# A change to a kernel

A Trainium2 kernel in raw Bass. Each change is traced through the code before it is run; then its result is given, and at the end why.

## The inputs

The reference program's inputs, by name, type and shape:

~~~text
x: float32 [3125, 256]
src: int32 [50000]
dst: int32 [50000]
L0_gnn_W1: float32 [256, 512]
L0_gnn_b1: float32 [512]
L0_gnn_W2: float32 [512, 512]
L0_gnn_b2: float32 [512]
L0_gnn_W3: float32 [512, 512]
L0_gnn_b3: float32 [512]
L0_gnn_Wfc: float32 [512, 256]
L0_gnn_bfc: float32 [256]
L0_ffn_gate_w: float32 [256, 8]
L0_ffn_gate_b: float32 [8]
L0_ffn_w1: float32 [8, 256, 1024]
L0_ffn_b1: float32 [8, 1024]
L0_ffn_w2: float32 [8, 1024, 256]
L0_ffn_b2: float32 [8, 256]
~~~

## The kernel

This version passes the check below. Parts that the changes do not touch are left out, as marked.

~~~python
from contextlib import ExitStack
import numpy as np
import concourse.bass as bass
from concourse import mybir
F32 = mybir.dt.float32
F32R = mybir.dt.float32r
F16 = mybir.dt.float16
I32 = mybir.dt.int32
U32 = mybir.dt.uint32
ALU = mybir.AluOpType
ACT = mybir.ActivationFunctionType
AX = mybir.AxisListType
RMAX = bass.bass_isa.ReduceOp.max
P = 128
N = 3125
D = 256
H = 512
NT = -(-N // P)
# ... lines 19 to 25 stand in the diff
KEYW = 1024
# ... lines 27 to 40 stand in the diff
CUTS = (0, 2, 8, NT)
NPIECE = len(CUTS) - 1
LT = 2
NG = -(-NT // LT)
GN = LT * P
NE = 8
F = 1024
FM = F // P
C = -(-5 * N // (4 * NE))
CE = C + C % 2
SLOTS = NE * C
ROW = D + 2
ST = -(-C // P)
FMAX = float(np.finfo(np.float32).max)
def build(nc, io):
# ... lines 56 to 58 left out
    with ExitStack() as ctx:
        def sb(name, shape, dt):
            return ctx.enter_context(nc.sbuf_tensor(name, shape, dt))
        def sem(name):
            return ctx.enter_context(nc.semaphore(name))
        t = {}
        at_at = -(-nc.sbuf_base // 32) * 32
        t["AT"] = sb("AT", [P, NT, NP], F16)
        work_at = -(-nc.sbuf_base // 32) * 32
        t["work"] = sb("work", [P, 13312], F32)
# ... lines 69 to 71 left out
        t["agg_parts"] = [[over_work(f"agg_{name}_{slot}", word + n * 4 * P, [4, P])
                           for n, name in enumerate(("hi", "lo"))] for slot, word in enumerate((12288, 4608, 8704))]
        t["ident"] = sb("ident", [P, P], F32)
        t["ident16"] = sb("ident16", [P, P], F16)
        for name, shape, dt in (
            ("stats", [P, NT, 6], F32), ("mean_var", [P, NT, 2], F32), ("rstd", [P, NT], F32),
# ... lines 78 to 93 left out
        t["x2_dram"] = nc.dram_tensor("x2_dram", (N, D), F32).ap()
        t["slots_out"] = nc.dram_tensor("slots_out", (SLOTS, D), F32).ap()
# ... lines 96 to 98 left out
        free_words, at = t["AT"][:, :, :].rearrange("p t n -> p (t n)").bitcast(F32), 0
        t["free"] = {}
        for name, words, pattern, sizes in (
            ("x2", NT * D, "p (t d) -> p t d", dict(t=NT)),
            ("wfc", 4 * D, "p (k n) -> p k n", dict(k=4)), ("bfc", D, None, {}),
            ("gate_w", 2 * NE, "p (k e) -> p k e", dict(k=2)), ("gate_b", NE, None, {}),
            ("xnt", 2 * 2 * P, "p (r k m) -> p r k m", dict(r=2, k=2)), ("junk", D, None, {}),
            ("w1_in", 2 * 2 * F, "p (r k f) -> p r k f", dict(r=2, k=2)), ("w2_in", FM * D, "p (k d) -> p k d", dict(k=FM)),
            ("w1_hi_0", 2 * F, "r", [2, F]), ("w1_lo_0", 2 * F, "r", [2, F]), ("w1_hi_1", 2 * F, "r", [2, F]),
            ("w1_lo_1", 2 * F, "r", [2, F]), ("w2_hi", FM * D, "r", [FM, D]), ("w2_lo", FM * D, "r", [FM, D]),
            ("hid_full", 3 * CE, "p (r c) -> p r c", dict(r=3)), ("y_st", ST * D, "p (s d) -> p s d", dict(s=ST)),
            ("b2", NE * D, "p (e d) -> p e d", dict(e=NE)),
# ... lines 111 to 122 left out
        assert at <= NT * NP // 2
        w2_at = at_at + 4 * w2_word
        t["wfc_parts"] = [nc.alloc_sbuf_tensor_at(f"wfc_{name}", [P, 4, D], F32R, offset=w2_at + n * 16 * D)
                          for n, name in enumerate(("hi", "lo"))]
        t["h3t_parts"] = [[nc.alloc_sbuf_tensor_at(f"h3t_{name}_{slot}", [P, 4, P], F32R,
                                                   offset=w2_at + 32 * D + (2 * slot + n) * 16 * P)
                           for n, name in enumerate(("hi", "lo"))] for slot in range(2)]
        assert 8 * D + 16 * P <= 2 * FM * D
        for name in ("tri", "ones"):
            t["free"][name] = t["free"][name].bitcast(F16)
        t["free"]["b1_rows"] = t["free"]["b1_rows"][0:NE * FM, :]
        adjacency(nc, io, t, E, EFULL, EREST)
        convolutions(nc, io, t)
        experts(nc, io, t)
def adjacency(nc, io, t, E, EFULL, EREST):
    with ExitStack() as ctx:
        def sb(name, shape, dt):
            return ctx.enter_context(nc.sbuf_tensor(name, shape, dt))
        def sem(name):
            return ctx.enter_context(nc.semaphore(name))
# ... lines 143 to 152 stand in the diff
        key_f, low_f, win_f = (prep_f[:, n * ET:(n + 1) * ET] for n in range(5, 8))
        o = 8 * ET
        win_ids = prep_f[:, o:o + NW]
        tile_no = prep_f[:, o + NW:o + NW + 8]
        wmin = prep_f[:, o + NW + 8:o + NW + 12]
        wmax = prep_f[:, o + NW + 12:o + NW + 16]
        o += NW + 16
        from_lo = prep_f[:, o:o + NW * ETB].rearrange("p (w b) -> p w b", b=ETB)
        to_hi = prep_f[:, o + NW * ETB:o + 2 * NW * ETB].rearrange("p (w b) -> p w b", b=ETB)
        o += 2 * NW * ETB
        reach = prep_f[:, o:o + 2 * NW * ETB].rearrange("p (w b) -> p w b", b=ETB)
        reach_1 = prep_f[:, o + 2 * NW * ETB:o + 2 * NW * ETB + 2 * NW]
# ... lines 165 to 173 stand in the diff
        root = sb("root", [P, NT], F32)
# ... lines 175 to 182 stand in the diff
        x_blank = sem("x_blank")
        x_in = sem("x_in")
        pool_step = sem("pool_step")
        consts_set = sem("consts_set")
        dve_step = sem("dve_step")
        fields_set = sem("fields_set")
        turned = sem("turned")
        keys_set = sem("keys_set")
        reach_set = sem("reach_set")
        reach_max = sem("reach_max")
        ranges_set = sem("ranges_set")
        oh_ready = sem("oh_ready")
        oh_free = sem("oh_free")
        win_ready = sem("win_ready")
# ... lines 197 to 203 stand in the diff
        @block.sync
        def _(sp):
            sp.wait_ge(edges_blank, 2)
            for name, ints in (("dst", dst_i), ("src", src_i)):
                full = EFULL // P * P
                sp.dma_start(ints[:, 0:full].rearrange("p (b e) -> p b e", e=P),
                             io[name][0:full * P].rearrange("(b p e) -> p b e", p=P, e=P)).then_inc(edges_in, 16)
                sp.dma_start(ints[0:EFULL - full, full:full + P],
                             io[name][full * P:EFULL * P].rearrange("(p e) -> p e", e=P)).then_inc(edges_in, 16)
                sp.dma_start(ints[EFULL - full:EFULL - full + 1, full:full + EREST],
                             io[name][EFULL * P:E].rearrange("(p e) -> p e", p=1)).then_inc(edges_in, 16)
            sp.wait_ge(x_blank, 1)
            sp.dma_start(x_all[:, 0:NT - 1, :],
                         io["x"][0:(NT - 1) * P, :].rearrange("(t p) d -> p t d", p=P)).then_inc(x_in, 16)
            sp.dma_start(x_all[0:LAST, NT - 1, :], io["x"][(NT - 1) * P:N, :]).then_inc(x_in, 16)
        @block.gpsimd
        def _(pool):
            pool.memset(dst_i[:, 3 * P:4 * P], NOWHERE).then_inc(edges_blank, 1)
            pool.memset(src_i[:, 3 * P:4 * P], NOWHERE).then_inc(edges_blank, 1)
            pool.memset(x_all[:, NT - 1, :], 0.0).then_inc(x_blank, 1)
            pool.memset(ident[:, :], 0.0).then_inc(pool_step, 1)
            pool.wait_ge(pool_step, 1)
            pool.affine_select(out=ident[:, :], in_=ident[:, :], compare_op=ALU.not_equal, fill=1.0, base=0,
                               pattern=[[-1, P]], channel_multiplier=1).then_inc(pool_step, 1)
            pool.wait_ge(pool_step, 2)
            pool.tensor_copy(ident16[:, :], ident[:, :]).then_inc(consts_set, 1)
            pool.iota(win_ids, [[1, NW]], base=0, channel_multiplier=0,
                      allow_small_or_imprecise_dtypes=True).then_inc(consts_set, 1)
            pool.iota(tile_no[:, 0:4], [[P, ETB]], base=1, channel_multiplier=1,
                      allow_small_or_imprecise_dtypes=True).then_inc(consts_set, 1)
            pool.iota(tile_no[:, 4:8], [[-P, ETB]], base=ET, channel_multiplier=-1,
                      allow_small_or_imprecise_dtypes=True).then_inc(consts_set, 1)
            pool.iota(iota16, [[1, WCOL]], base=0, channel_multiplier=0,
# ... lines 237 to 255 stand in the diff
            def then(ins):
                done[0] += 1
# ... lines 258 to 277 stand in the diff
                                       ALU.is_ge, ALU.mult))
                dve.scalar_tensor_tensor(out=reach[:, 0:NW, b], in0=win_ids, scalar=wmax[:, b:b + 1],
                                         in1=to_hi[:, :, b], op0=ALU.is_le, op1=ALU.mult)
# ... lines 281 to 300 stand in the diff
            tile = dve.alloc_register("dve_edge_tile")
            range_regs = [dve.alloc_register(f"dve_range_{n}") for n in range(2 * WPT)]
            dve.reg_mov(slot, 0)
# ... lines 304 to 335 stand in the diff
                then(dve.tensor_tensor(newton[:, :], r[:, :], r[:, :], ALU.mult))
                then(dve.scalar_tensor_tensor(out=newton[:, :], in0=newton[:, :], scalar=-0.5, in1=value[:, :],
                                              op0=ALU.mult, op1=ALU.mult))
                then(dve.scalar_tensor_tensor(out=r[:, :], in0=newton[:, :], scalar=1.5, in1=r[:, :],
                                              op0=ALU.add, op1=ALU.mult))
        @block.scalar
        def _(act):
            act.sem_inc(turn_out, 1)
# ... lines 344 to 352 stand in the diff
                act.wait_ge(turn_ready, d * TURNS + i + 1)
                into = AT[:, d:d + 1, :] if isinstance(d, int) else AT[:, bass.ds(d, 1), :]
                act.activation(into[:, :, i * TBLK * P:(i * TBLK + k) * P].rearrange("p a n -> p (a n)"),
                               turn_ps[:, i % 2, 0:k * P], ACT.Copy).then_inc(turn_out, 1)
# ... lines 357 to 364 stand in the diff
                for half in range(2):
                    destinations(pair * 2 + (half + 1), 1 - half)
            for i in range(TURNS):
                turned_out(NT - 1, i)
            act.wait_ge(roots_set, 1)
            act.activation(root[:, :], deg[:, :], ACT.Sqrt).then_inc(roots_set, 1)
# ... lines 371 to 377 stand in the diff
                    pe.wait_ge(keys_set, n)
# ... lines 379 to 408 stand in the diff
                if i == 0:
                    pe.wait_ge(win_out, (d + 1) * WPT)
                pe.wait_ge(turn_out, d * TURNS + max(i - 1, 0) + 1)
                for k in range(min(TBLK, NT - i * TBLK)):
# ... lines 413 to 432 stand in the diff
            return ctx.enter_context(nc.semaphore(name))
        AT, work, ident, ident16 = t["AT"], t["work"], t["ident"], t["ident16"]
        mean_var, rstd, dinv, logits = t["mean_var"], t["rstd"], t["dinv"], t["logits"]
        scale, stats2, mean_var2, var2, root2, rstd2, newton2 = (
            t[name] for name in ("scale", "stats2", "mean_var2", "var2", "root2", "rstd2", "newton2"))
        h_dram, agg_dram = t["h_dram"], t["agg_dram"]
        h_in = work[:, 0:3200].rearrange("p (t f) -> p t f", t=NT)
        parts = [work[:, a:a + 3200].bitcast(F16).rearrange("p (c t f) -> p c t f", c=2, t=NT)
                 for a in (3200, 6400)]
        agg_st = work[:, 9600:9600 + N]
        w_hi, w_lo = t["w_parts"]
        agg_parts = t["agg_parts"]
        bias = work[:, 4096:4096 + H]
        w_in = work[:, 4608:4608 + 2 * H].rearrange("p (k n) -> p k n", k=2)
        agg_in = [work[:, a:a + 4 * GN].rearrange("p (k n) -> p k n", k=4) for a in range(5632, 5632 + 3 * 4 * GN, 4 * GN)]
        y_ring = work[:, 9728:9728 + 2 * H].rearrange("p (r n) -> p r n", r=2)
        h_ring = work[:, 9728 + 2 * H:9728 + 5 * H].rearrange("p (r n) -> p r n", r=3)
# ... lines 450 to 455 left out
        banks = ctx.enter_context(nc.psum_tensor("banks", [P, 8, 512], F32))
# ... lines 457 to 479 left out
        first = [sum(KF[:layer]) for layer in range(4)]
# ... lines 481 to 486 left out
        block = ctx.enter_context(nc.Block())
        @block.sync
        def _(sp):
            stored = 0
            for layer, k in enumerate(KF):
                for j in range(k):
                    n = first[layer] + j
# ... lines 494 to 506 left out
                    else:
                        for i, (a, b) in enumerate(zip(CUTS, CUTS[1:])):
                            if j == 0:
                                for place in range(3):
                                    sp.wait_ge(h_stored[place], 16 * len(range(place, (layer - 1) * NT + b, 3)))
# ... lines 512 to 514 left out
                def load_aggregates(g):
                    nonlocal chunks_in
                    a, b = g * GN, min(N, (g + 1) * GN)
                    while chunks_in < CH and CS[chunks_in] < b:
                        sp.wait_ge(agg_stored[chunks_in], 16 * first[layer + 1])
# ... lines 520 to 522 left out
                for j in range(k):
                    n = first[layer] + j
                    if n == first[layer] + k - 1:
# ... lines 526 to 528 left out
                        for half in range(k // 2):
                            halves = first[layer] // 2 + half
                            if half:
                                sp.wait_ge(w_lo_set, halves)
                            sp.dma_start(w_in, weights[layer][0].rearrange("(k p) n -> p k n", p=P)
                                         [:, 2 * half:2 * half + 2, :]).then_inc(w_landed, 16)
# ... lines 535 to 543 left out
                for g in range(NG + 3):
# ... lines 545 to 548 left out
                    if layer == 2 and g < NG:
                        tiles = range(g * LT, min(NT, (g + 1) * LT))
                        if tiles[-1] == NT - 1:
                            assert len(tiles) == 1
# ... lines 553 to 556 left out
                    if layer == 2 and g == 0:
                        sp.dma_start(wfc, io["L0_gnn_Wfc"].rearrange("(k p) n -> p k n", p=P)).then_inc(heads_landed, 16)
                        sp.dma_start(bfc, io["L0_gnn_bfc"].rearrange("(o n) -> o n", o=1)
                                     .to_broadcast([P, D])).then_inc(heads_landed, 16)
# ... lines 561 to 567 left out
                    if layer == 2 and g == 5:
                        sp.dma_start(z["b2"], io["L0_ffn_b2"].rearrange("(o e) d -> o (e d)", o=1)
                                     .to_broadcast([P, NE * D])).then_inc(t["b_landed"], 16)
# ... lines 571 to 591 left out
        def _(pool):
# ... lines 593 to 597 left out
            for layer, k in enumerate(KF):
# ... lines 599 to 602 left out
                for tile in range(NT if layer < 2 else NT + 3):
# ... lines 604 to 613 left out
                    if layer == 2 and tile >= 3:
# ... lines 615 to 617 left out
                        pool.tensor_tensor(x2[0:m, tile - 3, :], x2[0:m, tile - 3, :], bfc[0:m, :],
                                           ALU.add).then_inc(xb_set, 1)
# ... lines 620 to 623 left out
        def _(dve):
            done = [0]
            def then(ins):
                done[0] += 1
                ins.then_inc(conv_step, 1)
                dve.wait_ge(conv_step, done[0])
# ... lines 630 to 636 left out
            def residual(tile):
# ... lines 638 to 640 left out
                dve.tensor_tensor(x2[0:m, tile, :], banks[0:m, 4 + tile % 2, 0:D], x2[0:m, tile, :],
                                  ALU.add).then_inc(x2_set, 1)
                dve.wait_ge(x2_set, tile + 1)
                then(dve.bn_stats(stats2[0:m, tile, :], x2[0:m, tile, :]))
                then(dve.bn_aggr(mean_var2[0:m, tile, :], stats2[0:m, tile, :]))
                dve.tensor_scalar(var2[0:m, tile:tile + 1], mean_var2[0:m, tile, 1:2], 1e-5, None,
                                  ALU.add).then_inc(var_set, 1)
            def normed(tile):
# ... lines 649 to 654 left out
                then(dve.scalar_tensor_tensor(out=r, in0=a, scalar=1.5, in1=r, op0=ALU.add, op1=ALU.mult))
                dve.tensor_scalar(xn2[0:m, tile, 0:D], x2[0:m, tile, :], mean_var2[0:m, tile, 0:1], r,
# ... lines 657 to 659 left out
            for layer, k in enumerate(KF):
                for j in range(k):
                    n = first[layer] + j
                    for i, (a, b) in enumerate(zip(CUTS, CUTS[1:])):
                        dve.wait_ge(h_landed[i], landed(n, i))
                        if layer == 0:
                            for tile in range(a, b):
                                last = dve.tensor_scalar(h_in[:, tile, :], h_in[:, tile, :], mean_var[:, tile, 0:1],
                                                         rstd[:, tile:tile + 1], ALU.subtract, ALU.mult)
                            last.then_inc(norm_set, 1)
# ... lines 670 to 675 left out
                for half in range(k // 2):
                    halves = first[layer] // 2 + half + 1
                    dve.wait_ge(w_hi_set, halves)
                    dve.tensor_tensor(w_lo[:, 2 * half:2 * half + 2, :], w_in,
                                      w_hi[:, 2 * half:2 * half + 2, :].bitcast(F32), ALU.subtract).then_inc(w_lo_set, 1)
                aggregate_out(first[layer + 1] - 1, layer)
                dve.wait_ge(bias_landed, 16 * (layer + 1))
                for tile in range(NT + 4):
                    if tile < NT:
# ... lines 685 to 689 left out
                        if tile < 2:
                            for c in range(CH):
                                dve.wait_ge(agg_stored[c], 16 * first[layer + 1])
                        dve.scalar_tensor_tensor(out=y_ring[0:m, at % 2, :], in0=banks[0:m, tile % 2, :],
                                                 scalar=dinv[0:m, tile:tile + 1], in1=bias[0:m, :],
                                                 op0=ALU.mult, op1=ALU.add).then_inc(z_out, 1)
                    if layer < 2 and 1 <= tile <= NT:
# ... lines 697 to 699 left out
                        dve.tensor_reduce(peak[0:m, tile - 1:tile], h_ring[0:m, at % 3, :], AX.X,
# ... lines 701 to 716 left out
                if layer < 2:
                    dve.wait_ge(peak_set, (layer + 1) * NT)
                    dve.tensor_reduce(peak_1[:, :], peak[:, :], AX.X, ALU.max).then_inc(peak_row, 1)
                    dve.wait_ge(peak_found, layer + 1)
                    then(dve.tensor_scalar(expo[:, 0:1], peak_all[:, :].bitcast(I32), 23, None,
                                           ALU.logical_shift_right))
                    then(dve.tensor_scalar(expo[:, 1:2], expo[:, 0:1], -1.0, 268.0, ALU.mult, ALU.add))
                    then(dve.tensor_scalar(expo[:, 1:2], expo[:, 1:2], 253.0, None, ALU.min))
                    then(dve.tensor_scalar(expo[:, 2:3], expo[:, 1:2], -1.0, 254.0, ALU.mult, ALU.add))
                    dve.tensor_scalar(scale[:, layer + 1, :].bitcast(I32), expo[:, 1:3], 23, None,
                                      ALU.logical_shift_left).then_inc(scale_set, 1)
            dve.wait_ge(zeros_set, 2)
            for a, b, m in ((0, NT - 1, P), (NT - 1, NT, LAST)):
                dve.wait_ge(logit_ready, NT)
                dve.tensor_tensor(logits[0:m, a:b, :],
                                  banks[0:m, 7, a * NE:b * NE].rearrange("p (t e) -> p t e", e=NE),
                                  gate_b[0:m, :].rearrange("p (o e) -> p o e", o=1).to_broadcast([m, b - a, NE]),
                                  ALU.add).then_inc(conv_step, 1)
        @block.scalar
        def _(act):
# ... lines 737 to 745 left out
            def agg_high(layer, tile):
# ... lines 747 to 750 left out
                if tile < 3 and agg_parts[at % 3] is agg_parts[0]:
                    for c in range(CH):
                        act.wait_ge(agg_stored[c], 16 * first[layer + 1])
# ... lines 754 to 758 left out
            def turned_out(tile):
                m = rows(tile)
                act.wait_ge(h3_turned, tile + 1)
                if tile >= 2:
                    act.wait_ge(o_ready, tile - 1)
                act.activation(h3t_parts[tile % 2][0][:, :, 0:m],
                               banks[:, 2 + tile % 2, :].rearrange("p (k m) -> p k m", k=4)[:, :, 0:m],
                               ACT.Copy).then_inc(h3t_hi_set, 1)
# ... lines 767 to 779 left out
            for layer, k in enumerate(KF):
                if layer:
                    act.wait_ge(scale_set, layer)
                for j in range(k):
                    n = first[layer] + j
# ... lines 785 to 794 left out
                act.wait_ge(parts_set, NPIECE * first[layer + 1])
                for half in range(k // 2):
                    act.wait_ge(w_landed, 16 * (first[layer] // 2 + half + 1))
                    act.activation(w_hi[:, 2 * half:2 * half + 2, :], w_in, ACT.Copy).then_inc(w_hi_set, 1)
                aggregate_out(first[layer + 1] - 1, layer)
                agg_high(layer, 0)
                agg_high(layer, 1)
                for tile in range(NT + 5):
# ... lines 803 to 824 left out
                    if layer == 2:
# ... lines 826 to 828 left out
                        if 0 <= tile - 1 < NT:
                            turned_out(tile - 1)
# ... lines 831 to 835 left out
        def _(pe):
            def turn_h3(tile):
# ... lines 838 to 841 left out
                for kk in range(4):
                    mm = pe.transpose(banks[:, 2 + tile % 2, kk * P:kk * P + m],
                                      h_ring[0:m, (2 * NT + tile) % 3, kk * P:(kk + 1) * P], ident[0:m, 0:m])
                mm.then_inc(h3_turned, 1)
            def head(tile):
# ... lines 847 to 853 left out
                for kk in range(4):
                    for a, b in ((hi, wfc_hi), (hi, wfc_lo), (lo, wfc_hi)):
                        mm = pe.matmul(banks[0:m, 4 + tile % 2, 0:D], a[:, kk, 0:m], b[:, kk, :],
                                       start=(kk == 0 and a is hi and b is wfc_hi), stop=(kk == 3 and a is lo))
                mm.then_inc(o_ready, 1)
            def turn_xn(tile):
# ... lines 860 to 863 left out
                for kk in range(2):
                    mm = pe.transpose(banks[:, 6, (tile % 2) * 2 * P + kk * P:(tile % 2) * 2 * P + kk * P + m],
                                      xn2[0:m, tile, kk * P:(kk + 1) * P], ident[0:m, 0:m])
                mm.then_inc(xn_turned, 1)
            def gate(tile):
                m = rows(tile)
                pe.wait_ge(xnt_set, tile + 1)
                for kk in range(2):
                    mm = pe.matmul(banks[0:m, 7, tile * NE:(tile + 1) * NE], xnt[:, tile % 2, kk, 0:m],
                                   gate_w[:, kk, :], start=(kk == 0), stop=(kk == 1))
                mm.then_inc(logit_ready, 1)
            for layer, k in enumerate(KF):
                for j in range(k):
                    n = first[layer] + j
                    pe.wait_ge(parts_set, NPIECE * n + 1)
                    for c in range(CH):
# ... lines 880 to 882 left out
                        for part in range(2):
                            pe.matmul(banks[:, c, 0:CS[c + 1] - CS[c]], parts[n % 2][:, part, 0, :],
                                      AT[:, 0, CS[c]:CS[c + 1]], start=(part == 0), stop=False)
                    for i in range(NPIECE):
                        if i:
                            pe.wait_ge(parts_set, NPIECE * n + i + 1)
                        with pe.Fori(max(1, CUTS[i]), min(NT - 1, CUTS[i + 1])) as d:
                            for part in range(2):
                                for c in range(CH):
                                    pe.matmul(banks[:, c, 0:CS[c + 1] - CS[c]],
                                              parts[n % 2][:, part, bass.ds(d, 1), :].rearrange("p a f -> p (a f)"),
                                              AT[:, bass.ds(d, 1), CS[c]:CS[c + 1]].rearrange("p a n -> p (a n)"),
                                              start=False, stop=False)
                    for c in range(CH):
                        for part in range(2):
                            mm = pe.matmul(banks[:, c, 0:CS[c + 1] - CS[c]], parts[n % 2][:, part, NT - 1, :],
                                           AT[:, NT - 1, CS[c]:CS[c + 1]], start=False, stop=(part == 1))
                        mm.then_inc(agg_ready, 1)
                pe.wait_ge(agg_out_act, first[layer + 1] * nact)
                pe.wait_ge(agg_out_dve, first[layer + 1] * ndve)
                pe.wait_ge(w_lo_set, first[layer + 1] // 2)
                for tile in range(NT if layer < 2 else NT + 5):
                    if tile < NT:
# ... lines 906 to 911 left out
                        for kk in range(k):
                            for a, b in ((hi, w_hi), (hi, w_lo), (lo, w_hi)):
                                mm = pe.matmul(banks[0:m, tile % 2, :], a[:, kk, 0:m], b[:, kk, :],
                                               start=(kk == 0 and b is w_hi and a is hi),
                                               stop=(kk == k - 1 and a is lo))
                        mm.then_inc(z_ready, 1)
# ... lines 918 to 921 left out
def experts(nc, io, t):
    with ExitStack() as ctx:
        def sem(name):
            return ctx.enter_context(nc.semaphore(name))
        work, ident, logits, z = t["work"], t["ident"], t["logits"], t["free"]
# ... lines 927 to 934 left out
        back = xn2[:, :, 0:D]
        a = 2 * FM * CE + 4 * CE
        xs = [work[:, a + n * ST * ROW:a + (n + 1) * ST * ROW].rearrange("p (s d) -> p s d", s=ST) for n in range(2)]
        after_xn = xn2.rearrange("p t d -> p (t d)")[:, 0:4 * ST * D].rearrange("p (n s d) -> p n s d", n=4, s=ST)
# ... lines 939 to 942 left out
        def small(*shape, dt=F32):
# ... lines 944 to 946 left out
            v = work[:, lo:lo + n]
# ... lines 948 to 950 left out
        top, total, inv, idx8, pos, kept, place, token, target = (small(NT) for _ in range(9))
        hot16 = small(NT * NE // 2).bitcast(F16)
# ... lines 953 to 955 left out
        banks = ctx.enter_context(nc.psum_tensor("expert_banks", [P, 8, 512], F32))
        consts_set, pool_step, gate_step = sem("ffn_consts_set"), sem("ffn_pool_step"), sem("gate_step")
# ... lines 958 to 981 left out
        block = ctx.enter_context(nc.Block())
        @block.sync
        def _(sp):
# ... lines 985 to 1015 left out
            flag = sp.value_load(t["bad_i"][0:1, 0:1], min_val=0, max_val=1)
# ... lines 1017 to 1023 left out
        def _(pool):
# ... lines 1025 to 1027 left out
            pool.iota(e_less, [[0, NT], [1, NE]], base=-NE, channel_multiplier=0,
                      allow_small_or_imprecise_dtypes=True).then_inc(consts_set, 1)
            pool.iota(token, [[P, NT]], base=SLOTS, channel_multiplier=1,
                      allow_small_or_imprecise_dtypes=True).then_inc(consts_set, 1)
            pool.memset(finite[:, :], 0.0).then_inc(consts_set, 1)
            pool.iota(nobody[:, :], [[P, ST]], base=N, channel_multiplier=1,
                      allow_small_or_imprecise_dtypes=True).then_inc(consts_set, 1)
# ... lines 1035 to 1037 left out
            pool.memset(ones, 1.0).then_inc(consts_set, 1)
            pool.wait_ge(pool_step, 2)
            pool.affine_select(out=e_valid[:, NT - 1, :], in_=e_valid[:, NT - 1, :], compare_op=ALU.is_ge, fill=1.0,
                               base=LAST - 1, pattern=[[0, NE]], channel_multiplier=-1).then_inc(consts_set, 1)
            pool.affine_select(out=tri, in_=tri, compare_op=ALU.is_ge, fill=0.0, base=0, pattern=[[1, P]],
                               channel_multiplier=-1).then_inc(consts_set, 1)
            pool.wait_ge(target_set, 4)
            for tile in range(NT):
                m = rows(tile)
                pool.indirect_dma_start(
                    out=slots_in[:, :], out_offset=bass.IndirectOffsetOnAxis(ap=scatter_idx[0:m, tile:tile + 1], axis=0),
# ... lines 1049 to 1052 left out
            def fetch(e):
# ... lines 1054 to 1056 left out
                for s in range(ST):
                    m = slot_rows(s)
                    pool.indirect_dma_start(
                        out=x_rows[0:m, e % 2, s, :], out_offset=None, in_=x2_dram[:, :],
                        in_offset=bass.IndirectOffsetOnAxis(ap=token_idx[0:m, e % 2, s:s + 1], axis=0),
# ... lines 1062 to 1067 left out
            for e in range(NE):
                if e + 1 < NE:
                    fetch(e + 1)
                for s in range(ST):
                    m = slot_rows(s)
                    pool.wait_ge(out_rows_set, ST * e + s + 1)
                    pool.indirect_dma_start(
                        out=io["out"][:, :],
                        out_offset=bass.IndirectOffsetOnAxis(ap=token_idx[0:m, e % 2, s:s + 1], axis=0),
# ... lines 1077 to 1081 left out
            flag = pool.value_load(t["bad_i"][0:1, 0:1], min_val=0, max_val=1)
            with pool.If(flag > 0):
                pool.wait_ge(y_stored, 32 * NE)
                pool.wait_ge(out_rows_out, 16 * ST * NE)
                for tile in range(NT):
                    m = rows(tile)
                    pool.indirect_dma_start(
                        out=back[0:m, tile, :], out_offset=None, in_=slots_out[:, :],
                        in_offset=bass.IndirectOffsetOnAxis(ap=gather_idx[0:m, tile:tile + 1], axis=0),
                    ).then_inc(gathered[tile], 16)
        @block.vector
        def _(dve):
            done = [0]
            def then(ins):
                done[0] += 1
                ins.then_inc(gate_step, 1)
                dve.wait_ge(gate_step, done[0])
# ... lines 1099 to 1108 left out
            dve.wait_ge(consts_set, 7)
            then(dve.tensor_tensor(cand, eq, e_less, ALU.mult))
            then(dve.tensor_reduce(idx8, cand, AX.X, ALU.min))
            dve.tensor_tensor(hot, e_valid, by_expert(idx8), ALU.is_equal).then_inc(hot_set, 1)
# ... lines 1113 to 1124 left out
            dve.tensor_scalar(xn2[:, :, D], token, float(1 - SLOTS), None, ALU.add).then_inc(target_set, 1)
            dve.tensor_copy(xn2[:, :, D + 1], weight[:, :]).then_inc(target_set, 1)
            dve.tensor_scalar(gather_idx[:, :], place, float(SLOTS - 1), None, ALU.min).then_inc(target_set, 1)
# ... lines 1128 to 1140 left out
            def tokens_of(e):
# ... lines 1142 to 1152 left out
                dve.tensor_tensor(token_idx[:, e % 2, :], slot_token[:, :], nobody[:, :], ALU.add).then_inc(token_idx_set, 1)
# ... lines 1154 to 1158 left out
            for e in range(NE):
                for m in range(FM):
# ... lines 1161 to 1164 left out
                    if m < 4:
                        half = slice(m // 2 * FM // 2, (m // 2 + 1) * FM // 2)
                        if m == 0:
                            dve.wait_ge(t["w2_landed"], 16 * (e + 1))
                        if m % 2 == 0:
                            dve.tensor_copy(w2_hi[:, half, :], w2_in[:, half, :]).then_inc(w2_hi_set, 1)
# ... lines 1171 to 1181 left out
                for s in range(ST):
                    m = slot_rows(s)
                    dve.wait_ge(y_ready, e * ST + s + 1)
                    dve.tensor_tensor(y_st[0:m, s, :], banks[0:m, 5 + s % 2, 0:D], b2[0:m, e, :],
                                      ALU.add).then_inc(y_out, 1)
# ... lines 1187 to 1194 left out
                    dve.scalar_tensor_tensor(out=out_rows[0:m, e % 2, s, :], in0=y_st[0:m, s, :],
                                             scalar=xs[e % 2][0:m, s, D + 1:D + 2], in1=x_rows[0:m, e % 2, s, :],
                                             op0=ALU.mult, op1=ALU.add).then_inc(out_rows_set, 1)
# ... lines 1198 to 1202 left out
            dve.tensor_scalar(bad[:, 0:1], finite_1[:, :], -1.0, 1.0, ALU.mult, ALU.add).then_inc(bad_row, 1)
# ... lines 1204 to 1207 left out
            with dve.If(flag > 0):
# ... lines 1209 to 1216 left out
                for tile in range(NT):
# ... lines 1218 to 1229 left out
                    dve.sem_inc(sum_set, 1)
# ... lines 1231 to 1262 left out
        def _(pe):
            pe.wait_ge(t["b_landed"], 32)
            pe.transpose(banks[:, 5, 0:NE * FM], b1_rows, ident[0:NE * FM, 0:NE * FM]).then_inc(b1_turned, 1)
            pe.wait_ge(consts_set, 7)
            pe.wait_ge(hot_set, 1)
            pe.matmul(banks[:, 7, 0:NT * NE], tri, hot16, start=True, stop=False, skip_group_check=True)
            for back_by in range(1, NT):
                mm = pe.matmul(banks[:, 7, back_by * NE:NT * NE], ones, hot16[:, 0:(NT - back_by) * NE],
                               start=False, stop=(back_by == NT - 1), skip_group_check=True)
            mm.then_inc(counted, 1)
            def turn_slots(e):
                pe.wait_ge(xs_landed[e % 2], 32 * (e // 2 + 1))
                for k in range(2):
                    if e:
                        pe.wait_ge(xst_lo_set, 2 * (e - 1) + k + 1)
                    for s in range(ST):
                        m = slot_rows(s)
                        mm = pe.transpose(banks[:, k, s * P:s * P + m], xs[e % 2][0:m, s, k * P:(k + 1) * P],
                                          ident[0:m, 0:m])
                    mm.then_inc(xs_turned, 1)
            turn_slots(0)
            for e in range(NE):
# ... lines 1285 to 1289 left out
                for m in range(FM):
# ... lines 1291 to 1293 left out
                    for k in range(2):
                        for a, b in ((w1_hi, xst_hi), (w1_hi, xst_lo), (w1_lo, xst_hi)):
                            mm = pe.matmul(banks[:, 2 + g % 3, 0:CE], a[:, k, m * P:(m + 1) * P], b[:, k, :],
                                           start=(k == 0 and a is w1_hi and b is xst_hi),
                                           stop=(k == 1 and a is w1_lo))
                    mm.then_inc(hid_ready, 1)
# ... lines 1300 to 1304 left out
                for s in range(ST):
# ... lines 1306 to 1309 left out
                    for k in range(FM):
                        if s == 0:
                            pe.wait_ge(hid_lo_set, e * FM + k + 1)
                        for a, b in ((hid_hi, w2_hi), (hid_hi, w2_lo), (hid_lo, w2_hi)):
                            mm = pe.matmul(banks[0:m, 5 + s % 2, 0:D], a[:, k, s * P:s * P + m], b[:, k, :],
                                           start=(k == 0 and a is hid_hi and b is w2_hi),
                                           stop=(k == FM - 1 and a is hid_lo))
                    mm.then_inc(y_ready, 1)
# ... lines 1318 to 1333 left out
~~~

## The check

Each version is built for the chip and then run in the instruction-level simulator with its race detector on. The run must end, and the outputs must be finite and agree with the reference within bounds. A version can fail by a data race, a semaphore race, a deadlock, NaN or inf, wrong values, a read of memory that it has not written, or a refusal by the build. The simulator fills memory that was never written with NaN and refuses most reads of bytes that still belong to an earlier tile.

## Change 1, to the kernel above

~~~diff
--- before.py
+++ after.py
@@ -19,7 +19,7 @@
 assert NT % 2 == 1
 NP = NT * P
 LAST = N - (NT - 1) * P
-WD = 32
+WD = 16
 NW = NP // WD
 WPT = P // WD
 WCOL = NT * WD
@@ -27,14 +27,13 @@
 ETB = 4
 ET = ETB * P
 NOWHERE = 4095
-GT = 4
-HT = 2
+RING = 8
+WBUF = 4
 OHW = WCOL + P
 TBLK = 4
 TURNS = -(-NT // TBLK)
-PIECES = [range(2 * q, min(2 * q + 2, TURNS)) for q in range(WPT)]
-MAXGROUPS = ET // GT
-MAXSTEPS = 2 * NW * MAXGROUPS
+assert TURNS < WPT
+MAXSTEPS = NW * ET
 KF = (D // P, H // P, H // P)
 CH = 7
 CS = [c * N // CH for c in range(CH + 1)]
@@ -143,10 +142,17 @@
         AT, work, ident, ident16 = t["AT"], t["work"], t["ident"], t["ident16"]
         stats, mean_var, rstd, dinv = t["stats"], t["mean_var"], t["rstd"], t["dinv"]
         counts = work[:, 0:3200].bitcast(F16).rearrange("p (r s d) -> p r s d", r=2, s=NT)
-        row_sums = work[:, 3200:6400].rearrange("p (s d) -> p s d", s=NT)
-        one_hots = work[:, 6400:6400 + GT * OHW // 2].bitcast(F16).rearrange("p (g c) -> p g c", g=GT)
-        x_all = AT[:, :, :].rearrange("p t n -> p (t n)").bitcast(F32)[:, NT * NP // 2 - NT * D:].rearrange(
-            "p (t d) -> p t d", t=NT)
+        o = 3200
+        one_hots = work[:, o:o + RING * OHW // 2].bitcast(F16).rearrange("p (g c) -> p g c", g=RING)
+        o += RING * OHW // 2
+        edges = work[:, o:o + 2 * ET].rearrange("p (t k) -> p t k", k=2)
+        o += 2 * ET
+        iota16 = work[:, o:o + WCOL // 2].bitcast(F16)
+        o += WCOL // 2
+        zero16 = work[:, o:o + WCOL // 2].bitcast(F16)
+        o += WCOL // 2
+        x_all = work[:, o:o + NT * D].rearrange("p (t d) -> p t d", t=NT)
+        assert o + NT * D <= 13312
         prep = AT[:, :, :].rearrange("p t n -> p (t n)").bitcast(I32)
         dst_i, src_i, key_i, low_i, tmp_i = (prep[:, n * ET:(n + 1) * ET] for n in range(5))
         prep_f = AT[:, :, :].rearrange("p t n -> p (t n)").bitcast(F32)
@@ -165,9 +171,6 @@
         reach_all = prep_f[:, o + 2 * NW * ETB + 2 * NW:o + 2 * NW * ETB + 4 * NW]
         lo_f = prep_f[:, o + 2 * NW * ETB + 4 * NW:o + 2 * NW * ETB + 5 * NW]
         n_f = prep_f[:, o + 2 * NW * ETB + 5 * NW:o + 2 * NW * ETB + 6 * NW]
-        n_i = prep[:, o + 2 * NW * ETB + 6 * NW:o + 2 * NW * ETB + 7 * NW]
-        edges = work[:, 8256:8256 + 2 * ET].rearrange("p (t k) -> p t k", k=2)
-        iota16 = work[:, 9280:9280 + WCOL // 2].bitcast(F16)
         win_keys = sb("win_keys", [P, NW], F32)
         ranges = sb("ranges", [P, NW, 2], I32)
         deg = sb("deg", [P, NT], F32)
@@ -175,8 +178,9 @@
         vroot = sb("vroot", [P, NT], F32)
         var = sb("var", [P, NT], F32)
         newton = sb("newton", [P, NT], F32)
-        win_ps = ctx.enter_context(nc.psum_tensor("win_ps", [P, 2, 1024], F32))
+        win_ps = ctx.enter_context(nc.psum_tensor("win_ps", [P, WBUF, 512], F32))
         turn_ps = ctx.enter_context(nc.psum_tensor("turn_ps", [P, 2, TBLK * P], F32))
+        deg_ps = ctx.enter_context(nc.psum_tensor("deg_ps", [P, 512], F32))
         prep_ps = ctx.enter_context(nc.psum_tensor("prep_ps", [P, 512], F32))
         edges_blank = sem("edges_blank")
         edges_in = sem("edges_in")
@@ -197,7 +201,7 @@
         win_out = sem("win_out")
         turn_ready = sem("turn_ready")
         turn_out = sem("turn_out")
-        summed = sem("summed")
+        deg_added = sem("deg_added")
         stats_set = sem("stats_set")
         roots_set = sem("roots_set")
         block = ctx.enter_context(nc.Block())
@@ -237,19 +241,9 @@
                       allow_small_or_imprecise_dtypes=True).then_inc(consts_set, 1)
             pool.iota(win_keys[:, :], [[KEYW, NW]], base=0, channel_multiplier=0,
                       allow_small_or_imprecise_dtypes=True).then_inc(consts_set, 1)
+            pool.memset(zero16, 0.0).then_inc(consts_set, 1)
             pool.wait_ge(reach_set, 1)
             pool.partition_all_reduce(reach_all, reach_1, P, RMAX).then_inc(reach_max, 1)
-            pool.sem_inc(summed, 1)
-            pool.wait_ge(win_out, WPT)
-            pool.tensor_copy(row_sums, counts[:, 0, :, :]).then_inc(summed, 1)
-            def add(i, half):
-                pool.wait_ge(win_out, (i * 2 + half + 2) * WPT)
-                pool.wait_ge(summed, i * 2 + half + 2)
-                pool.tensor_tensor(row_sums, row_sums, counts[:, 1 - half, :, :], ALU.add).then_inc(summed, 1)
-            with pool.Fori(0, NT // 2 - 1) as i:
-                for half in range(2):
-                    add(i, half)
-            add(NT // 2 - 1, 0)
         @block.vector
         def _(dve):
             done = [0]
@@ -258,20 +252,20 @@
                 ins.then_inc(dve_step, 1)
                 dve.wait_ge(dve_step, done[0])
             dve.wait_ge(edges_in, 96)
-            then(dve.tensor_scalar(key_i, dst_i, 5, 10, ALU.logical_shift_right, ALU.logical_shift_left))
-            then(dve.tensor_scalar(tmp_i, src_i, 7, 5, ALU.logical_shift_right, ALU.logical_shift_left))
+            then(dve.tensor_scalar(key_i, dst_i, 4, 10, ALU.logical_shift_right, ALU.logical_shift_left))
+            then(dve.tensor_scalar(tmp_i, src_i, 7, 4, ALU.logical_shift_right, ALU.logical_shift_left))
             then(dve.tensor_tensor(key_i, key_i, tmp_i, ALU.bitwise_or))
             then(dve.tensor_scalar(tmp_i, dst_i, WD - 1, None, ALU.bitwise_and))
             then(dve.tensor_tensor(key_i, key_i, tmp_i, ALU.bitwise_or))
             then(dve.tensor_scalar(low_i, src_i, P - 1, None, ALU.bitwise_and))
-            then(dve.tensor_scalar(tmp_i, dst_i, 5, None, ALU.logical_shift_right))
+            then(dve.tensor_scalar(tmp_i, dst_i, 4, None, ALU.logical_shift_right))
             dve.tensor_copy(key_f, key_i).then_inc(fields_set, 1)
             dve.tensor_copy(low_f, low_i).then_inc(fields_set, 1)
             then(dve.tensor_copy(win_f, tmp_i))
             wins = win_f.rearrange("p (b e) -> p b e", b=ETB)
             then(dve.tensor_reduce(wmin, wins, AX.X, ALU.min))
             then(dve.tensor_reduce(wmax, wins, AX.X, ALU.max))
-            dve.wait_ge(consts_set, 6)
+            dve.wait_ge(consts_set, 7)
             for b in range(ETB):
                 dve.tensor_scalar(to_hi[:, :, b], win_ids, wmin[:, b:b + 1], tile_no[:, b:b + 1], ALU.is_ge, ALU.mult)
                 then(dve.tensor_scalar(from_lo[:, :, b], win_ids, wmin[:, b:b + 1], tile_no[:, 4 + b:5 + b],
@@ -281,20 +275,14 @@
                 then(dve.scalar_tensor_tensor(out=reach[:, NW:2 * NW, b], in0=win_ids, scalar=wmax[:, b:b + 1],
                                               in1=from_lo[:, :, b], op0=ALU.is_le, op1=ALU.mult))
             dve.tensor_reduce(reach_1, reach, AX.X, ALU.max).then_inc(reach_set, 1)
-            dve.wait_ge(x_in, 32)
-            for tile in range(NT):
-                dve.bn_stats(stats[:, tile, :], x_all[:, tile, :]).then_inc(stats_set, 1)
             for n, (field, kept) in enumerate(((key_f, 0), (low_f, 1))):
                 dve.wait_ge(turned, n + 1)
                 dve.tensor_copy(edges[:, :, kept], prep_ps[:, :]).then_inc(keys_set, 1)
             dve.wait_ge(reach_max, 1)
             then(dve.tensor_scalar(lo_f, reach_all[:, NW:2 * NW], -1.0, float(ET), ALU.mult, ALU.add))
             then(dve.tensor_tensor(n_f, reach_all[:, 0:NW], lo_f, ALU.subtract))
-            then(dve.tensor_scalar(n_f, n_f, 1.0, float(GT - 1), ALU.max, ALU.add))
-            then(dve.tensor_copy(n_i, n_f))
-            dve.tensor_scalar(ranges[:, :, 0], n_i, GT.bit_length() - 1, None, ALU.logical_shift_right).then_inc(ranges_set, 1)
-            then(dve.tensor_scalar(lo_f, lo_f, float(ET - GT), None, ALU.min))
-            dve.tensor_copy(ranges[:, :, 1], lo_f).then_inc(ranges_set, 1)
+            dve.tensor_scalar(ranges[:, :, 0], n_f, 1.0, None, ALU.max).then_inc(ranges_set, 1)
+            dve.tensor_scalar(ranges[:, :, 1], lo_f, float(ET - 1), None, ALU.min).then_inc(ranges_set, 1)
             dve.wait_ge(ranges_set, 2)
             dve.wait_ge(keys_set, 2)
             slot = dve.alloc_register("dve_slot")
@@ -304,32 +292,32 @@
             with dve.Fori(0, NT) as d:
                 dve.load(range_regs, ranges[0:1, bass.ds(d * WPT, WPT), :].rearrange("p w r -> p (w r)"))
                 for q in range(WPT):
-                    n = dve.snap(range_regs[2 * q], min_val=1, max_val=MAXGROUPS)
+                    n = dve.snap(range_regs[2 * q], min_val=1, max_val=ET)
                     dve.reg_mov(tile, range_regs[2 * q + 1])
                     with dve.Fori(0, n):
                         c = dve.snap(slot, min_val=0, max_val=MAXSTEPS)
-                        first = dve.snap(tile, min_val=0, max_val=ET - GT)
-                        for g in range(GT):
-                            if g % HT == 0:
-                                dve.wait_ge(oh_free, c + (g // HT + 1))
-                            dve.tensor_scalar(one_hots[:, g, 0:WCOL], iota16, win_keys[:, bass.ds(d * WPT + q, 1)],
-                                              edges[:, bass.ds(first + g, 1), 0], ALU.add, ALU.is_equal)
-                            last = dve.tensor_scalar(one_hots[:, g, WCOL:OHW], iota16[:, 0:P],
-                                                     edges[:, bass.ds(first + g, 1), 1], None, ALU.is_equal)
-                            if g % HT == HT - 1:
-                                last.then_inc(oh_ready, 1)
-                        dve.reg_add(slot, slot, GT // HT)
-                        dve.reg_add(tile, tile, GT)
+                        now = dve.snap(tile, min_val=0, max_val=ET - 1)
+                        place = c & (RING - 1)
+                        dve.wait_ge(oh_free, c + 1)
+                        dve.tensor_scalar(one_hots[:, bass.ds(place, 1), 0:WCOL].rearrange("p a c -> p (a c)"), iota16,
+                                          win_keys[:, bass.ds(d * WPT + q, 1)], edges[:, bass.ds(now, 1), 0],
+                                          ALU.add, ALU.is_equal)
+                        dve.tensor_scalar(one_hots[:, bass.ds(place, 1), WCOL:OHW].rearrange("p a c -> p (a c)"),
+                                          iota16[:, 0:P], edges[:, bass.ds(now, 1), 1], None,
+                                          ALU.is_equal).then_inc(oh_ready, 1)
+                        dve.reg_add(slot, slot, 1)
+                        dve.reg_add(tile, tile, 1)
+            dve.wait_ge(x_in, 32)
+            for tile in range(NT):
+                dve.bn_stats(stats[:, tile, :], x_all[:, tile, :]).then_inc(stats_set, 1)
             dve.wait_ge(stats_set, NT)
             for tile in range(NT):
                 last = dve.bn_aggr(mean_var[:, tile, :], stats[:, tile, :])
             then(last)
             then(dve.tensor_scalar(var[:, :], mean_var[:, :, 1], 1e-5, None, ALU.add))
-            dve.wait_ge(summed, NT)
-            then(dve.tensor_reduce(deg[:, :], row_sums, AX.X, ALU.add))
-            dve.wait_ge(win_out, NT * WPT)
-            then(dve.tensor_reduce(newton[:, :], counts[:, 0, :, :], AX.X, ALU.add))
-            dve.tensor_tensor(deg[:, :], deg[:, :], newton[:, :], ALU.add).then_inc(roots_set, 1)
+            dve.wait_ge(deg_added, NT + 1)
+            dve.tensor_reduce(deg[:, :], deg_ps[:, 0:WCOL].rearrange("p (s d) -> p s d", d=WD), AX.X,
+                              ALU.add).then_inc(roots_set, 1)
             dve.wait_ge(roots_set, 3)
             for value, r in ((var, rstd), (deg, dinv)):
                 then(dve.reciprocal(r[:, :], (vroot if r is rstd else root)[:, :]))
@@ -344,9 +332,9 @@
             def window_out(d, half, q):
                 act.wait_ge(win_ready, d * WPT + q + 1)
                 if not isinstance(d, int) and q == 0:
-                    act.wait_ge(summed, d)
+                    act.wait_ge(deg_added, d)
                 act.activation(counts[:, half, :, q * WD:(q + 1) * WD],
-                               win_ps[:, q % 2, 0:WCOL].rearrange("p (s d) -> p s d", d=WD),
+                               win_ps[:, q % WBUF, 0:WCOL].rearrange("p (s d) -> p s d", d=WD),
                                ACT.Copy).then_inc(win_out, 1)
             def turned_out(d, i):
                 k = min(TBLK, NT - i * TBLK)
@@ -357,8 +345,8 @@
             def destinations(d, half):
                 for q in range(WPT):
                     window_out(d, half, q)
-                    for i in PIECES[q]:
-                        turned_out(d - 1, i)
+                    if q < TURNS:
+                        turned_out(d - 1, q)
             for q in range(WPT):
                 window_out(0, 0, q)
             with act.Fori(0, NT // 2) as pair:
@@ -371,7 +359,7 @@
             act.activation(vroot[:, :], var[:, :], ACT.Sqrt).then_inc(roots_set, 1)
         @block.tensor
         def _(pe):
-            pe.wait_ge(consts_set, 6)
+            pe.wait_ge(consts_set, 7)
             for n, field in enumerate((key_f, low_f)):
                 pe.wait_ge(fields_set, n + 1)
                 if n:
@@ -379,30 +367,31 @@
                 for b in range(ETB):
                     mm = pe.transpose(prep_ps[:, b * P:(b + 1) * P], field[:, b * P:(b + 1) * P], ident[:, :])
                 mm.then_inc(turned, 1)
+            pe.matmul(deg_ps[:, 0:WCOL], ident16[:, :], zero16, start=True, stop=False,
+                      skip_group_check=True).then_inc(deg_added, 1)
             pe.wait_ge(ranges_set, 2)
-            pe.sem_inc(oh_free, GT // HT)
+            pe.sem_inc(oh_free, RING)
             slot = pe.alloc_register("pe_slot")
             range_regs = [pe.alloc_register(f"pe_range_{n}") for n in range(2 * WPT)]
             pe.reg_mov(slot, 0)
-            def group(q, first):
+            def step(q, first):
                 c = pe.snap(slot, min_val=0, max_val=MAXSTEPS)
-                for g in range(GT):
-                    if g % HT == 0:
-                        pe.wait_ge(oh_ready, c + (g // HT + 1))
-                    for a, b in ((0, 512), (512, WCOL)):
-                        mm = pe.matmul(win_ps[:, q % 2, a:b], one_hots[:, g, WCOL:OHW], one_hots[:, g, a:b],
-                                       start=(first and g == 0), stop=False, skip_group_check=True)
-                    if g % HT == HT - 1:
-                        mm.then_inc(oh_free, 1)
-                pe.reg_add(slot, slot, GT // HT)
+                place = c & (RING - 1)
+                pe.wait_ge(oh_ready, c + 1)
+                pe.matmul(win_ps[:, q % WBUF, 0:WCOL],
+                          one_hots[:, bass.ds(place, 1), WCOL:OHW].rearrange("p a c -> p (a c)"),
+                          one_hots[:, bass.ds(place, 1), 0:WCOL].rearrange("p a c -> p (a c)"),
+                          start=first, stop=False, skip_group_check=True).then_inc(oh_free, 1)
+                pe.reg_add(slot, slot, 1)
             def window(d, q, n):
-                if not (isinstance(d, int) and q < 2):
-                    pe.wait_ge(win_out, d * WPT + q - 1)
-                group(q, True)
+                if not (isinstance(d, int) and q < WBUF):
+                    pe.wait_ge(win_out, d * WPT + (q - WBUF + 1))
+                step(q, True)
                 with pe.If(n > 1):
                     with pe.Fori(1, n):
-                        group(q, False)
-                into = win_ps[:, q % 2, 0:WD] if isinstance(d, int) else win_ps[:, q % 2, bass.ds(d * WD, WD)]
+                        step(q, False)
+                into = (win_ps[:, q % WBUF, 0:WD] if isinstance(d, int)
+                        else win_ps[:, q % WBUF, bass.ds(d * WD, WD)])
                 pe.matmul(into, ident16[:, :], ident16[:, q * WD:(q + 1) * WD], start=False, stop=True,
                           skip_group_check=True).then_inc(win_ready, 1)
             def turn(d, half, i):
@@ -413,20 +402,28 @@
                     mm = pe.matmul(turn_ps[:, i % 2, k * P:(k + 1) * P], counts[:, half, i * TBLK + k, :],
                                    ident16[:, :], start=True, stop=True)
                 mm.then_inc(turn_ready, 1)
+            def add_degrees(half, q):
+                mm = pe.matmul(deg_ps[:, 0:WCOL], ident16[:, :], counts[:, half, :, q * WD:(q + 1) * WD],
+                               start=False, stop=False, skip_group_check=True)
+                if q == WPT - 1:
+                    mm.then_inc(deg_added, 1)
             def destinations(d, half):
                 pe.load(range_regs, ranges[0:1, bass.ds(d * WPT, WPT), :].rearrange("p w r -> p (w r)"))
-                n_of = [pe.snap(range_regs[2 * q], min_val=1, max_val=MAXGROUPS) for q in range(WPT)]
+                n_of = [pe.snap(range_regs[2 * q], min_val=1, max_val=ET) for q in range(WPT)]
                 for q in range(WPT):
                     window(d, q, n_of[q])
                     if not isinstance(d, int):
-                        for i in PIECES[q]:
-                            turn(d - 1, 1 - half, i)
+                        if q < TURNS:
+                            turn(d - 1, 1 - half, q)
+                        add_degrees(1 - half, q)
             destinations(0, 0)
             with pe.Fori(0, NT // 2) as pair:
                 for half in range(2):
                     destinations(pair * 2 + (half + 1), 1 - half)
             for i in range(TURNS):
                 turn(NT - 1, 0, i)
+            for q in range(WPT):
+                add_degrees(0, q)
 def convolutions(nc, io, t):
     with ExitStack() as ctx:
         def sem(name):
~~~

### Trace

1. Inventory, in diff order.
 - Constants: WD 16, so NW = 3200/16 = 200, WPT = 8, WCOL = 400, OHW = 528; RING 8, WBUF 4, TURNS 7, MAXSTEPS 102400.
 - `work` is laid out again: one_hots, edges, iota16, zero16, x_all. `n_i` goes.
 - PSUM: win_ps `[P, 4, 512]`, new deg_ps.
 - Semaphores: `summed` becomes `deg_added`.
 - Pool: `zero16` memset in, the row_sums additions out.
 - DVE: shifts 5 to 4, `consts_set` 7, ranges written directly, one-slot ring, bn_stats moved late, deg read from deg_ps.
 - ACT: wait on `deg_added`, bank `q % WBUF`, turns at `q < TURNS`.
 - PE: zero matmul, `step`, new window wait, `add_degrees`.

2. `work` in words. counts take 2*25*128/2 = 3200, so 0..3200. one_hots take 8*528/2 = 2112, to 5312. edges 1024, to 6336. iota16 200, to 6536. zero16 200, to 6736. x_all 6400, to 13136, and the assert needs at most 13312. Nothing overlaps.

3. Scratch in AT: o = 4096, then 4312 after NW+16, 5912 after the two 800-word arrays. reach ends at 7512, reach_1 7912, reach_all 8312, lo_f 8512, n_f 8712, far inside 40000. Can ACT's AT writes hit scratch still in use? The first needs `turn_ready`, which follows PE's `wait_ge(ranges_set, 2)`, raised by the last DVE readers. Pool's reduction precedes `reach_max`, which DVE waits for. PE's transposes of key_f and low_f precede on its own queue. Ordered.

4. SBUF growth is win_keys +400 B and ranges +800 B per partition. Part of the list is left out, so no total can be formed; the growth is small. PSUM: win_ps 4 banks, turn_ps 2, deg_ps 1, prep_ps 1, exactly 8. A window is 400*4 = 1600 B, inside one bank.

5. Keys. `dst >> 4 << 10` plus `(src >> 7) << 4` plus `dst & 15`: the low part is at most 31*16+15 = 511, below KEYW 1024. Column s*16+dl is at most 399 for real nodes, and fp16 holds these integers. The largest real key is about 195*1024+399, exact in fp32. The NOWHERE edge has window 255 and matches none of 0..199.

6. Ranges. A window with no edge (196..199) has reach 0, so lo_f = 512 and n_f = -512; `max 1.0` gives n = 1 and `min 511` gives start 511. One tile is compared and matches nothing, yet it starts the bank with zeros. A used window runs lo..hi-1, at most 511, within `max_val=ET - 1`. The integer output of a float tensor_scalar gets exact whole numbers. Both writes increment ranges_set and are awaited at 2.

7. `consts_set`: ident16, win_ids, two tile_no, iota16, win_keys make 6; `pool.memset(zero16, 0.0)` makes 7. DVE and PE both wait for 7, so the zero matmul cannot read unwritten bytes.

8. Ring. PE gives `sem_inc(oh_free, RING)` = 8. DVE at c = 0 waits for 1, at c = 7 for 8, at c = 8 for 9, which means matmul 0 completed, and slot 8 & 7 = 0 was matmul 0's. A middle trip c = 100 uses slot 4 and waits for 101, meaning matmuls 0..92 are done; the last user of slot 4 was 92. PE waits for `oh_ready` c+1, posted by the second DVE write. The Trainium skill's PSUM page calls VectorE's queue strict FIFO and says MATMULs complete in program order, so the earlier write and the counts are covered.

9. Window banks. Window w = 8d+q uses bank q % 4, last used by w-4, since 8 is a multiple of 4. Reuse needs win_out at least w-3; the code waits for `d * WPT + (q - WBUF + 1)`, the same. At d = 0, q = 4: waits for 1. At d = 24, q = 7: 196, w = 199. ACT reads a bank only after its win_ready, and PE is then in other banks. The diagonal goes to `bass.ds(d * WD, WD)` with ident16 columns q*16 onward: source tile d, local source q*16+j, the right cells.

10. Could accumulation bits go wrong? `start=first` covers all 400 columns and clears only its own bank. deg_ps has a bank to itself; one start over 0:400, then only start=False. No other start clears its bits.

11. `deg_added` counts. The zero matmul gives 1; tile t's last add gives t+2. ACT at tile d overwrites tile d-2's half and needs d-2+2 = d: `act.wait_ge(deg_added, d)`. At d = 1: 1, met by the zero matmul. At d = 2: 2, from tile 0's add during PE's trip d = 1. At d = 24: 24, from tile 22. Do turns of tile d-2 also finish? They are issued at q = 0..6 of trip d-1, before the q = 7 add, and complete in order. Final value 1+25 = 26 = `NT + 1`. Closed.

12. Does add_degrees read counts before ACT writes them? At trip d, `turn(d-1, …, 0)` waits for win_out 8d, all eight windows of tile d-1, before `add_degrees(1 - half, 0)`. The tail has turn(24) waiting for 200 first, and tile 24 sits in half 0, as passed.

13. Deadlock at trip d. PE: w0, turn 0, add 0, w1... ACT: out w0, turned 0, out w1... PE's turn 0 wants window (d-1,7) out, which ACT reaches after turned_out(d-2,6), issued by PE in the prior trip. ACT's w0 needs deg_added d, already issued by PE. The turn i wait is unchanged: i = 2 needs 7(d-1)+2, turn 0 out, and ACT does that after w0. DVE's ring needs only PE progress. No cycle. At q = 7 both sides skip a turn.

14. deg_ps[p, s*16+dl] sums counts over d and q; reducing over dl gives the row sum that row_sums and DVE's own reduction of tile 24's counts gave together, diagonal included. Integer sums are exact. DVE reads after 26, with every matmul complete.

15. Removed waits. Pool's win_out waits go with its reads; DVE's `win_out, NT * WPT` goes with its read of counts. bn_stats moves after the edge loop, x_all is exclusive, and x_in 32 stands before it. var is finished through `then` before roots_set 1, so ACT reads it finished.

16. Builder questions. `add_degrees` passes a `[P, 25, 16]` moving view against a flat 400-column output; element counts agree and 400 is within 512. deg_ps never gets stop=True, but the group check is skipped, and the PSUM page says last_mm has no observable effect and a synchronised read inside a group is allowed. `c & (RING - 1)` and sixteen range registers per engine put more on the register machinery, and the declared wait bound is now 102401. The Trainium skill does not say what the builder caps here; actual counts depend on edge order. Residual risk, not a finding.

17. Weighing. Every traced count, bank and slot agrees. The riskiest new access is ACT's overwrite of a counts half while PE may still add degrees from it; `act.wait_ge(deg_added, d)` closes it. What remains is builder acceptance of the masked register, the register load and the 3-D moving view. The forecast is a pass.

Verdict before the run: it passes the check (chance of passing: 73 in 100).

### Result

The version passed the check. It also gave the right result on a Trainium2 chip.

## Why change 1 passed

A near version failed with a data race:

~~~text
PsumBankConflict: PSUM bank conflict (core 0): DVE READ(deg_ps) and the earlier PE WRITE(deg_ps) both use PSUM bank 6, partitions 0-31, and nothing orders them: the earlier instruction is PE instruction #1622 and engine DVE is only synchronized with PE instructions through #1589.
Prior Instruction I-2713 :  PE Matmult out=[dt.float32@deg_ps_set:[[512, 128], [1, 400]]] in=[dt.float16@work_set+112:[[26624, 128], [128, 25], [1, 16]], dt.float16@ident16_set:[[128, 128], [1, 128]]] start_tensor_calc=False stop_tensor_calc=False tile_size=(128, 128) tile_position=(0, 0)  update:S[deg_added]++1
[cut]
~~~

From that version to this one:

~~~diff
--- before.py
+++ after.py
@@ -316,5 +316,5 @@
             then(last)
             then(dve.tensor_scalar(var[:, :], mean_var[:, :, 1], 1e-5, None, ALU.add))
-            dve.wait_ge(deg_added, NT)
+            dve.wait_ge(deg_added, NT + 1)
             dve.tensor_reduce(deg[:, :], deg_ps[:, 0:WCOL].rearrange("p (s d) -> p s d", d=WD), AX.X,
                               ALU.add).then_inc(roots_set, 1)
~~~

The place most easily broken is DVE's read of `deg_ps`, which PE fills until the end of its program. The zero matmul raises `deg_added` to 1. Each `add_degrees(..., WPT - 1)` adds one, so tile t brings it to t + 2. Tile 23's add, in the last loop trip, gives 25; tile 24's add, in the tail `add_degrees(0, q)`, gives 26. `dve.wait_ge(deg_added, NT + 1)` asks for exactly 26, and PE's matmuls complete in program order, so all adds have landed.

The near version waited for `NT`, 25, which leaves the eight tail matmuls unordered with the `tensor_reduce`. Its message names that pair: DVE READ(deg_ps) against a PE Matmult with `update:S[deg_added]++1`. The operand `work_set+112` is half 0 at q = 7 (7 * 16 = 112), the very last add. Bank 6 is `deg_ps`, after four `win_ps` and two `turn_ps` banks.

The rule, one increment too few once an initial one is counted, comes from the code. The PSUM page adds that two engines on one bank and quadrant at once raise a hardware collision. The near version on a chip: not run.

The trace in hindsight. The forecast was right. Step 11 decided it, with "Final value 1+25 = 26 = `NT + 1`"; step 14 applied it to DVE's read. One step is false. Step 6: "A window with no edge (196..199) has reach 0". The row holding the EREST edges is likely filled up with `NOWHERE`, giving it `wmax` 255 (EREST's value is left out). Windows 196..199 then get reach from that one tile: n is still 1, but the start is that tile, not 511. Nothing matches either way. The pass settles step 16's doubts for the build: the masked slot, sixteen range registers and the `[P, 25, 16]` operand.

To carry over. When a PSUM accumulator is opened by an extra matmul that also increments the progress semaphore, count that increment in every wait, and check that the final reader's value is reached only by the tail's last add.
